# A change to a kernel

A Trainium2 kernel in Tile for eight cores. Each change is traced through the code before it is run; then its result is given, and at the end why.

## The inputs

From the reference program:

~~~python
kernel_name = 'mk_adaln_ffn_d1_seqx_r4_ec64cc'
~~~

The reference program's inputs, by name, type and shape, before any split over the cores:

~~~text
x: bfloat16 [64, 64, 1024]
cond_128: bfloat16 [64, 128]
fside_S_0: bfloat16 [64]
L0_cond_weight: bfloat16 [64, 16, 9]
L0_cond_c_weight: bfloat16 [64, 128]
L0_ffn_gate_w: bfloat16 [1025, 3]
L0_ffn_gate_b: bfloat16 [3]
L0_ffn_w1: bfloat16 [3, 1024, 1024]
L0_ffn_b1: bfloat16 [3, 1024]
L0_ffn_w2: bfloat16 [3, 1024, 1024]
L0_ffn_b2: bfloat16 [3, 1024]
~~~

## The kernel

This version passes the check below.

~~~python
import ml_dtypes
import numpy as np
from concourse import mybir, bass
from concourse.libnrt import TRN2_NUM_CORES_PER_NODE as NODE, PhysicalAddress, get_dma_mask_from_physical, logical_to_physical_core_id
from concourse.kernels.custom_comms.operand import DstId, remote_transfer
from concourse.kernels.custom_comms.mesh import tile_mesh_allgather_device
I32 = mybir.dt.int32
ET = mybir.EngineType
BF = mybir.dt.bfloat16
F32 = mybir.dt.float32
ALU = mybir.AluOpType
ACT = mybir.ActivationFunctionType
AX = mybir.AxisListType
def input_shard_spec():
    ax = ("core_a", "core_b", "hbm")
    return {"x": (ax, None, None), "cond_128": (ax, None)}
def consts():
    c = np.zeros((128, 200), np.float32)
    c[:, 0:128] = np.eye(128)
    c[:, 192:200] = 512 * np.arange(8)
    k = c[:, 128:192]
    g = np.arange(8) >= 2
    k[:8, 0:8] = np.arange(8) - np.array([6, 7] + [0] * 6)[:, None]
    k[:8, 8:16] = np.triu(np.ones((8, 8)), 1) * g[:, None] * g
    k[:8, 16:24] = g[:, None] == g
    k[:8, 36] = g
    k[:, 24:33] = [0, 0, 0, 2, 2, 2, 1, 1, 1]
    k[:8, 33] = np.arange(8)
    k[:, 34] = np.arange(128) % 64
    for r in range(4):
        k[32 * r + 8:32 * r + 11, 50:53] = np.eye(3)
    k[:, 38:46] = [2, 2, 4, 4, 6, 6, 8, 8]
    k[:, 46:50] = [1, 3, 5, 7]
    k[:, 56] = np.arange(128) // 16 % 2 == 0
    k[:, 57] = np.arange(128) // 16 % 2 == 1
    q = np.arange(128) % 32
    k[:, 58] = (q >= 4) & (q < 8)
    k[:, 59] = (q < 4) * 1.0 - k[:, 58]
    k[:, 60:64] = (q < 8)[:, None] & (q[:, None] % 4 == np.arange(4))
    return c.astype(ml_dtypes.bfloat16)
def cores(arm):
    lg = arm.logical % NODE
    ph = lambda q: logical_to_physical_core_id(q, arm.node_id_4, trn_type="TRN2")
    return lg % 8, ph(lg), lambda r: ph(lg - lg % 8 + r)
def kernel(tc, ins, outs):
    nc = tc.nc
    x, cond, cbias = ins["x"], ins["cond_128"], ins["fside_S_0"]
    cw, ccw = ins["L0_cond_weight"], ins["L0_cond_c_weight"]
    gw, gb = ins["L0_ffn_gate_w"], ins["L0_ffn_gate_b"]
    w1, b1, w2, b2 = ins["L0_ffn_w1"], ins["L0_ffn_b1"], ins["L0_ffn_w2"], ins["L0_ffn_b2"]
    out = outs[0]
    const_d = nc.inline_tensor(consts(), name="const_c")
    V = nc.vector
    OK = "the indices are computed in range"
    def load_regs(ap, eng, hi):
        return nc.values_load_multi_w_load_instructions(ap, engines=[eng], min_val=0, max_val=hi, skip_runtime_bounds_check_because=OK)[1]
    man = tc.manual_schedule(engines={ET.PE, ET.DVE, ET.Activation, ET.Pool})
    man.__enter__()
    man_sp = tc.manual_schedule(engines={ET.SP})
    man_sp.__enter__()
    with tc.sbuf_pool(name="cst", bufs=1) as cst, tc.sbuf_pool(name="wk", bufs=2) as wk:
        w1p_cm = tc.sbuf_pool(name="w1p", bufs=1)
        w1p = w1p_cm.__enter__()
        wn = cst.tile([64, 16, 9], BF, name="wn")
        nc.sync.dma_start(out=wn[:], in_=cw[:, :, :])
        cb = cst.tile([128, 200], BF, name="cb")
        nc.sync.dma_start(out=cb[:], in_=const_d[:])
        ident = cb[:, 0:128]
        xp = cst.tile([128, 4, 1040], BF, name="xp", tag="xp")
        warm = cst.tile([128, 512], BF, name="warm")
        V.memset(warm[:], 0.0)
        ones = cst.tile([128, 1], F32, name="ones")
        V.memset(ones[:], 1.0)
        V.memset(xp[:, :, 0:4], 0.0)
        V.memset(xp[:, :, 1028:1040], 0.0)
        hush = cst.tile([128, 2], F32, name="hush")
        nc.scalar.activation(hush[:, 0:1], ones[:], ACT.Exp)
        for p in range(4):
            nc.sync.dma_start(out=xp[:, p, 4:1028], in_=x[2 * p:2 * p + 2].rearrange("n c l -> (n c) l"))
        ccn = cst.tile([64, 128], BF, name="ccn")
        nc.gpsimd.dma_start(out=ccn[:], in_=ccw[:, :])
        cn = cst.tile([8, 128], BF, name="cn")
        nc.gpsimd.dma_start(out=cn[:], in_=cond[:, :])
        biasb = cst.tile([1, 64], BF, name="biasb")
        nc.gpsimd.dma_start(out=biasb[:], in_=cbias[:].unsqueeze(0))
        gwm = cst.tile([128, 8, 3], BF, name="gwm")
        nc.gpsimd.dma_start(out=gwm[:], in_=gw[0:1024, :].rearrange("(m s) e -> m s e", s=8))
        gwl = cst.tile([128, 3], BF, name="gwl")
        nc.gpsimd.dma_start(out=gwl[:], in_=gw[1024:1025, :].to_broadcast([128, 3]))
        gbb = cst.tile([128, 3], BF, name="gbb")
        nc.gpsimd.dma_start(out=gbb[:], in_=gb[:].unsqueeze(0).to_broadcast([128, 3]))
        W1 = [w1p.tile([128, 3, 8, 512], BF, name=f"w1_{hf}") for hf in range(2)]
        def load_w1(hf, e):
            nc.sync.dma_start(out=W1[hf][:, e], in_=w1[e, :, 512 * hf:512 * hf + 512].rearrange("(m s) f -> m s f", s=8))
        for e in range(3):
            load_w1(0, e)
        b1b = cst.tile([128, 3, 1024], BF, name="b1b")
        nc.sync.dma_start(out=b1b[:], in_=b1[:, :].unsqueeze(0).to_broadcast([128, 3, 1024]))
        load_w1(1, 0)
        load_w1(1, 1)
        gwp = cst.tile([128, 8, 32], BF, name="gwp")
        nc.gpsimd.memset(gwp[:], 0.0)
        nc.gpsimd.tensor_copy(gwp[:, :, 8:11], gwm[:])
        hT = cst.tile([128, 8, 8, 64], BF, name="hT", tag="hT")
        h0lo = cst.tile([128, 8, 8], BF, name="h0lo")
        h0f = cst.tile([128, 8, 8], F32, name="h0f")
        A = cst.tile([128, 8, 2], F32, name="A")
        ctx = cst.tile([128, 64], BF, name="ctx")
        ones1 = cst.tile([1, 128], BF, name="ones1")
        cTr = cst.tile([128, 4, 32], BF, name="cTr")
        sel = cst.tile([128, 4, 128], BF, name="sel", tag="at00")
        wr = cst.tile([128, 9, 64], BF, name="wr")
        hs = cst.tile([128, 8, 6, 64], BF, name="hs")
        info = cst.tile([8, 1], F32, name="info")
        inft = cst.tile([128, 24], BF, name="inft")
        infb = inft[0:8, :]
        ir = cst.tile([1, 3, 8], I32, name="ir")
        ip = cst.tile([1, 4, 2], I32, name="ip")
        lgh = cst.tile([128, 2, 8, 64], BF, name="lgh", tag="at01")
        lgs = cst.tile([128, 2, 8, 64], BF, name="lgs")
        pa_cm, pb_cm = tc.psum_pool(name="pa", bufs=1), tc.psum_pool(name="pb", bufs=1, side="right")
        pa, pb = pa_cm.__enter__(), pb_cm.__enter__()
        if True:
            T = [(pa if i >= 2 else pb).tile([128, 2, 512], F32, name=f"T{i}") for i in range(4)]
            wa, wb = T[2], T[3]
            def heat(n):
                for _ in range(n):
                    nc.tensor.matmul(T[1][:, 1, :], warm[:, 0:128], warm[:], start=True, stop=True)
            wm = cst.tile([64, 9, 2, 16], BF, name="wm")
            ck = cst.tile([128, 64], F32, name="ck")
            V.tensor_copy(ck[:], cb[:, 128:192])
            for c in range(2):
                V.tensor_scalar(out=wm[:, :, c, :], in0=wn[:].rearrange("o i k -> o k i"), scalar1=ck[0:64, 56 + c:57 + c], scalar2=None, op0=ALU.mult)
            heat(7)
            V.memset(cTr[:], 0.0)
            V.memset(ones1[:], 1.0)
            B = cst.tile([8, 3], F32, name="B")
            M = cst.tile([8, 3], F32, name="M")
            H = cst.tile([8, 2, 4], F32, name="H")
            Lo = cst.tile([8, 3], F32, name="Lo")
            V.memset(B[:], 0.0)
            V.memset(M[:, 0:1], 4.0)
            V.memset(M[:, 2:3], 5.0)
            V.memset(H[:], 0.0)
            od = cst.tile([8, 2, 3, 8], F32, name="od")
            V.memset(od[:], 0.0)
            V.memset(Lo[:], 0.0)
            V.memset(inft[:], 0.0)
            V.tensor_copy(infb[:, 17:18], ck[0:8, 33:34])
            V.tensor_copy(inft[:, 20:23], ck[:, 50:53])
            V.tensor_copy(sel[:], cb[:, 188:192].unsqueeze(2).to_broadcast([128, 4, 128]))
            nc.tensor.matmul(wb[:, 1, 0:64], ccn[:], ident[0:64, 0:64], start=True, stop=True)
            nc.tensor.matmul(wb[:, 1, 64:72], cn[:], ident[0:8, 0:8], start=True, stop=True)
            for k in range(9):
                for r in range(4):
                    ps = T[2 + k // 5][32 * r:32 * r + 32, 0, 64 * (k % 5):64 * (k % 5) + 64]
                    nc.tensor.matmul(ps, wm[:, 8 - k].rearrange("o c i -> o (c i)"), ident[0:64, 0:64], start=True, stop=True, skip_group_check=True, tile_position=(0, 32 * r))
            heat(1)
            V.tensor_copy(wr[:, 0:5, :], wa[:, 0, 0:320].rearrange("p (k c) -> p k c", c=64))
            nc.scalar.copy(wr[:, 5:9, :], wb[:, 0, 0:256].rearrange("p (k c) -> p k c", c=64))
            cwT = cst.tile([128, 64], BF, name="cwT")
            chi = cst.tile([128, 64], BF, name="chi")
            clo = cst.tile([128, 64], F32, name="clo")
            nc.scalar.copy(cwT[:], wb[:, 1, 0:64])
            for h in range(2):
                nc.scalar.copy(cTr[:, h:4:2, 0:8].rearrange("m i (g p) -> m i g p", g=2), wb[:, 1, 64:72].rearrange("m (p i) -> m i p", i=2).unsqueeze(2).to_broadcast([128, 2, 2, 4]))
            def context():
                cx = wa[:, 1, 0:64]
                nc.tensor.matmul(cx, cTr[:].rearrange("m r j -> m (r j)"), cwT[:], start=True, stop=False)
                nc.tensor.matmul(cx, ones1[:], biasb[:], start=False, stop=True)
                V.tensor_copy(chi[:], cx)
                V.tensor_scalar(out=clo[:], in0=cx, scalar1=ck[:, 58:59], scalar2=None, op0=ALU.mult)
                V.scalar_tensor_tensor(out=ctx[:], in0=chi[:], scalar=ck[:, 59:60], in1=clo[:], op0=ALU.mult, op1=ALU.add)
            for p in range(4):
                ps = T[2 * (p % 2):2 * (p % 2) + 2]
                for u in range(16):
                    if (p, u) == (0, 3):
                        context()
                    s0, s1 = max(0, u - 8), min(7, u)
                    for r in range(4):
                        nc.tensor.matmul(
                            ps[r // 2][:, r % 2, s0 * 32:(s1 + 1) * 32],
                            xp[32 * r:32 * r + 32, p, u:u + 1017:8],
                            wr[32 * r:32 * r + 32, 8 - u + s0:8 - u + s1 + 1, 32 * (r % 2):32 * (r % 2) + 32],
                            start=(u == 0), stop=False, skip_group_check=True)
                for r in range(4):
                    nc.tensor.matmul(ps[r // 2][:, r % 2, 0:256], sel[32 * r:32 * r + 32, p, :], ctx[32 * r:32 * r + 32, 32 * (r % 2):32 * (r % 2) + 32].unsqueeze(1).to_broadcast([32, 8, 32]), start=False, stop=True, skip_group_check=True)
                for n2 in range(2):
                    dst = hT[:, :, 2 * p + n2, :].rearrange("p s (h c) -> p h s c", h=2)
                    pv = ps[n2][:, :, 0:256].rearrange("p h (s c) -> p h s c", c=32)
                    if n2:
                        nc.scalar.copy(dst, pv)
                        nc.scalar.copy(h0f[:, 2 * p + 1, :], ps[1][:, 0, 0:256:32])
                        nc.scalar.copy(h0f[:, 2 * p, :], ps[0][:, 0, 0:256:32])
                    else:
                        V.tensor_copy(dst, pv)
                n = 2 * p
                junk = wk.tile([128, 8, 64], BF, name="junk", tag="t", bufs=3)
                for j, cs in enumerate((slice(0, 19), slice(19, 64))):
                    nc.scalar.activation(junk[:, :, cs], hT[:, :, n, cs], ACT.Abs, accum_out=A[:, n, j:j + 1])
                    V.tensor_reduce(out=A[:, n + 1, j:j + 1], in_=hT[:, :, n + 1, cs], op=ALU.add, axis=AX.XY, apply_absolute_value=True)
                nc.gpsimd.tensor_tensor(out=h0lo[:, n:n + 2, :], in0=h0f[:, n:n + 2, :], in1=hT[:, :, n:n + 2, 0].rearrange("p s n -> p n s"), op=ALU.subtract)
            g0, gs, RC, rows = T[2][0:8, 0, 256:259], T[2][0:8, 1, 256:258], T[3][0:8, 0, 256:262].rearrange("b (k e) -> b k e", k=2), T[3][0:1, 1, 256:280].rearrange("a (k b) -> a k b", k=3)
            zE = [T[0][:, 0, :], T[0][:, 1, :], T[1][:, 0, :]]
            logT = T[1][:, 1, :]
            todo = [(e, s) for e in range(3) for s in range(8)]
            def fill(n):
                for _ in range(min(n, len(todo))):
                    e, s = todo.pop(0)
                    nc.tensor.matmul(zE[e], hT[:, s, 0:2, :].rearrange("m n c -> m (n c)"), W1[0][:, e, s, :], start=(s == 0), stop=(s == 7), skip_group_check=True)
            fill(4)
            for s in range(8):
                nc.tensor.matmul(g0, hT[:, s, :, 0], gwm[:, s, :], start=(s == 0), stop=False, skip_group_check=True)
            for s in range(8):
                nc.tensor.matmul(g0, h0lo[:, :, s], gwm[:, s, :], start=False, stop=(s == 7), skip_group_check=True)
            for j in range(2):
                nc.tensor.matmul(gs[:, j:j + 1], A[:, :, j], ones[:], start=True, stop=True)
            for s in range(8):
                for g in (s % 4,):
                    nc.tensor.matmul(logT[32 * g:32 * g + 32, :], gwp[:, s, :], hT[:, s, :, :].rearrange("m n c -> m (n c)"), start=(s < 4), stop=(s >= 4), skip_group_check=True, tile_position=(0, 32 * g))
            fill(4)
            iota, tri, one8 = ck[0:8, 0:8], cb[0:8, 136:144], cb[0:8, 144:152]
            L = cst.tile([8, 3], F32, name="L")
            d = cst.tile([8, 8], F32, name="d")
            V.tensor_tensor(out=L[:], in0=g0, in1=gbb[0:8, :], op=ALU.add)
            V.tensor_scalar(out=d[:, 0:1], in0=gs[:, 0:1], scalar1=1.0 / (19 * 1024), scalar2=1e-8, op0=ALU.mult, op1=ALU.add)
            V.tensor_scalar(out=d[:, 1:2], in0=gs[:, 1:2], scalar1=1.0 / (45 * 1024), scalar2=None, op0=ALU.mult)
            V.tensor_scalar(out=L[:], in0=L[:], scalar1=d[:, 0:1], scalar2=None, op0=ALU.mult)
            V.reciprocal(d[:, 2:3], d[:, 0:1])
            V.scalar_tensor_tensor(out=L[:], in0=gwl[0:8, :], scalar=d[:, 1:2], in1=L[:], op0=ALU.mult, op1=ALU.add)
            V.tensor_tensor(out=info[:, 0:1], in0=d[:, 1:2], in1=d[:, 2:3], op=ALU.mult)
            Q = cst.tile([8, 3, 2], F32, name="Q")
            L0 = L[:, 0:1].to_broadcast([8, 2])
            V.tensor_tensor(out=Q[:, 0, :], in0=L0, in1=L[:, 1:3], op=ALU.is_ge)
            V.tensor_tensor(out=Q[:, 1:3, 0], in0=L0, in1=L[:, 1:3], op=ALU.is_lt)
            V.tensor_tensor(out=Q[:, 1, 1:2], in0=L[:, 1:2], in1=L[:, 2:3], op=ALU.is_ge)
            V.tensor_tensor(out=Q[:, 2, 1:2], in0=L[:, 1:2], in1=L[:, 2:3], op=ALU.is_lt)
            W = cst.tile([8, 3], F32, name="W")
            V.tensor_tensor(out=W[:], in0=Q[:, :, 0], in1=Q[:, :, 1], op=ALU.add)
            V.tensor_tensor(out=infb[:, 1:10].rearrange("b (k e) -> b k e", k=3), in0=W[:].unsqueeze(1).to_broadcast([8, 3, 3]),
                            in1=ck[0:8, 24:33].rearrange("b (k e) -> b k e", k=3), op=ALU.is_equal)
            X = infb[:, 1:4]
            nc.tensor.matmul(RC[:, 1, :], one8, X, start=True, stop=True)
            nc.tensor.matmul(RC[:, 0, :], tri, X, start=True, stop=True)
            fill(8)
            logS = wk.tile([128, 512], F32, name="logS", tag="zb", bufs=4)
            nc.scalar.copy(logS[:], logT)
            nc.scalar.copy(lgh[:, 0].rearrange("e n c -> e (n c)"), logS[:])
            nc.gpsimd.tensor_tensor(out=lgh[:, 1].rearrange("e n c -> e (n c)"), in0=logS[:], in1=lgh[:, 0].rearrange("e n c -> e (n c)"), op=ALU.subtract)
            V.tensor_copy(Lo[:, 1:2], X[:, 0:1])
            V.tensor_scalar(out=Lo[:, 0:1], in0=X[:, 0:1], scalar1=-1.0, scalar2=1.0, op0=ALU.mult, op1=ALU.add)
            lf = cst.tile([8, 3], F32, name="lf")
            lx = cst.tile([8, 3], F32, name="lx")
            t0 = cst.tile([8, 3], F32, name="t0")
            t1 = cst.tile([8, 3], F32, name="t1")
            V.tensor_tensor(out=od[:, 0], in0=RC[:, 1, :].unsqueeze(2).to_broadcast([8, 3, 8]), in1=ck[0:8, 38:46].unsqueeze(1).to_broadcast([8, 3, 8]), op=ALU.is_ge)
            V.tensor_tensor(out=od[:, 1, :, 0:4], in0=RC[:, 1, :].unsqueeze(2).to_broadcast([8, 3, 4]), in1=ck[0:8, 46:50].unsqueeze(1).to_broadcast([8, 3, 4]), op=ALU.is_equal)
            V.tensor_reduce(out=H[:, :, 1:4], in_=od[:], op=ALU.add, axis=AX.X)
            V.tensor_tensor(out=lf[:], in0=RC[:, 0, :], in1=H[:, 0, 1:4], op=ALU.is_equal)
            V.tensor_tensor(out=B[:, 1:3], in0=H[:, 0, 0:2], in1=H[:, 0, 1:3], op=ALU.add)
            V.tensor_scalar(out=M[:, 1:2], in0=H[:, 1, 1:2], scalar1=4.0, scalar2=None, op0=ALU.add)
            V.tensor_tensor(out=lx[:], in0=X, in1=lf[:], op=ALU.mult)
            V.tensor_tensor(out=t0[:], in0=RC[:, 0, :], in1=B[:], op=ALU.add)
            V.tensor_tensor(out=lf[:], in0=lf[:], in1=M[:], op=ALU.mult)
            V.scalar_tensor_tensor(out=t1[:], in0=H[:, 1, 1:4], scalar=1.0, in1=Lo[:], op0=ALU.subtract, op1=ALU.add)
            V.tensor_reduce(out=d[:, 3:4], in_=lx[:], op=ALU.add, axis=AX.X)
            V.tensor_tensor(out=t0[:], in0=t0[:], in1=lf[:], op=ALU.max)
            V.tensor_scalar(out=t1[:], in0=t1[:], scalar1=-1.0, scalar2=None, op0=ALU.mult)
            V.scalar_tensor_tensor(out=t0[:], in0=t0[:], scalar=ck[0:8, 36:37], in1=X, op0=ALU.mult, op1=ALU.mult)
            S = infb[:, 10:16].rearrange("b (k e) -> b k e", k=2)
            V.scalar_tensor_tensor(out=S[:, 0, :], in0=t1[:], scalar=d[:, 3:4], in1=Lo[:], op0=ALU.mult, op1=ALU.add)
            V.tensor_reduce(out=d[:, 4:5], in_=t0[:], op=ALU.add, axis=AX.X)
            V.tensor_tensor(out=t1[:], in0=X, in1=S[:, 0, :], op=ALU.add)
            oh = cst.tile([8, 2, 8], BF, name="oh")
            V.tensor_scalar(out=oh[:, 0, :], in0=iota, scalar1=d[:, 4:5], scalar2=None, op0=ALU.is_equal)
            V.tensor_scalar(out=oh[:, 1, :], in0=iota, scalar1=d[:, 4:5], scalar2=2.0, op0=ALU.is_equal, op1=ALU.mult)
            V.tensor_scalar(out=S[:, 1, :], in0=t1[:], scalar1=-1.0, scalar2=1.0, op0=ALU.mult, op1=ALU.add)
            nc.tensor.matmul(rows[:, 0, :], infb[:, 17:18], oh[:, 0, :], start=True, stop=True)
            for k in range(2):
                for e in range(1, 3):
                    nc.tensor.matmul(rows[:, 1 + k, :], S[:, k, e:e + 1], oh[:, e - 1, :], start=(e == 1), stop=(e == 2))
            fill(24)
            V.tensor_copy(ip[:], rows[:, 1:3, 0:8:2].rearrange("a k p -> a p k"))
            V.tensor_copy(ir[:], rows)
            rn = []
            for q in range(6):
                if q in (0, 2):
                    rn += load_regs(ir[0:1, 0, q:(6 if q else 2)], ET.DVE, 7)
                V.tensor_copy(hs[:, :, q, :], hT[:, :, bass.ds(rn[q], 1), :].rearrange("m s n c -> m s (n c)"))
            for q in range(6):
                V.tensor_copy(lgs[:, :, q, :], lgh[:, :, bass.ds(rn[q], 1), :].rearrange("e h n c -> e h (n c)"))
            V.tensor_copy(lgs[:, :, 6:8, :], lgh[:, :, 0:2, :])
            pk = ip[:].rearrange("a p k -> a (p k)")
            re = load_regs(pk[:, 0:2], ET.PE, 2)
            rd = load_regs(pk, ET.DVE, 2)
            rx = load_regs(ir[0:1, 2, 4:8], ET.DVE, 2)
            sx = load_regs(ir[0:1, 2, 4:8], ET.SP, 2)
            rs = load_regs(ir[0:1, 0, 0:6], ET.SP, 7)
            V.tensor_copy(infb[:, 0:1], info[:])
            V.tensor_tensor(out=infb[:, 16:17], in0=info[:, 0:1], in1=infb[:, 0:1], op=ALU.subtract)
            nc.scalar.copy(lgs[0:8, 0, :, :], oh[:, 0, :].unsqueeze(2).to_broadcast([8, 8, 64]))
        nat = lambda p: (hs, 2 * p) if p < 3 else (hT, 0)
        lhs = lambda p, s: nat(p)[0][:, s, nat(p)[1]:nat(p)[1] + 2, :].rearrange("m n c -> m (n c)")
        one = lambda ap: ap.rearrange("m a f -> m (a f)")
        b1m = cst.tile([128, 1536], BF, name="b1m")
        w1x, w2x, xr = {}, {}, {}
        W2 = [cst.tile([128, 3, 8, 512], BF, name=f"w2_{dh}") for dh in range(2)]
        b2b = cst.tile([128, 3, 1024], BF, name="b2b")
        def load_w1x(hf, p):
            w1x[hf, p] = w1p.tile([128, 8, 512], BF, name=f"w1x{hf}{p}", tag="w1x")
            V.tensor_copy(w1x[hf, p][:].unsqueeze(1), W1[hf][:, bass.ds(rx[2 * p - 3], 1), :, :])
        def load_w2(dh, e):
            nc.sync.dma_start(out=W2[dh][:, e], in_=w2[e, :, 512 * dh:512 * dh + 512].rearrange("(j p) d -> p j d", p=128))
        def load_w2x(dh, p):
            tag, w = (("hT", 512), ("xp", 520))[dh]
            w2x[dh, p] = cst.tile([128, 8, w], BF, name=f"w2x{dh}{p}", tag=tag)
            V.tensor_copy(w2x[dh, p][:, :, 0:512].unsqueeze(1), W2[dh][:, bass.ds(rx[2 * p - 3], 1), :, :])
        def load_xr(p):
            xr[p] = wk.tile([128, 1024], BF, name="xr", tag="xr", bufs=4)
            if p == 3:
                nc.sync.dma_start(out=xr[p][:], in_=x[0:2].rearrange("n c l -> (n c) l"))
            else:
                for h in range(2):
                    nc.sync.dma_start(out=xr[p][64 * h:64 * h + 64, :], in_=x[bass.ds(rs[2 * p + h], 1)].rearrange("n c l -> (n c) l"))
        def load_b1m(cs, src, r):
            for h in range(2):
                nc.sync.dma_start(out=b1m[64 * h:64 * h + 64, cs], in_=b1[bass.ds(sx[r + h], 1), src].to_broadcast([64, src.stop - src.start]))
        load_w1(1, 2)
        load_b1m(slice(0, 1024), slice(0, 1024), 0)
        load_b1m(slice(1024, 1536), slice(512, 1024), 2)
        for dh in range(2):
            for e in range(3):
                load_w2(dh, e)
        nc.sync.dma_start(out=b2b[:], in_=b2[:, :].unsqueeze(0).to_broadcast([128, 3, 1024]))
        zn = []
        for e in range(3):
            zn.append(wk.tile([128, 512], F32, name=f"zn{e}", tag="xr", bufs=4))
            nc.scalar.copy(zn[e][:], zE[e])
            nc.gpsimd.tensor_tensor(out=zn[e][:], in0=zn[e][:], in1=b1b[:, e, 0:512], op=ALU.add)
        pa_cm.__exit__(None, None, None)
        pb_cm.__exit__(None, None, None)
        pz_cm, po_cm = tc.psum_pool(name="pz", bufs=2), tc.psum_pool(name="po", bufs=2, side="right")
        pz, po = pz_cm.__enter__(), po_cm.__enter__()
        K = cst.tile([128, 4, 3], F32, name="K")
        C = cst.tile([128, 4, 2, 3], F32, name="C")
        C2 = cst.tile([128, 4, 2], F32, name="C2")
        ti = cst.tile([128, 4, 18], F32, name="ti")
        rowf = cst.tile([128, 4], F32, name="rowf")
        def gates_mm(pz):
            gt = pz.tile([128, 4, 32], F32, name="gt", bufs=1)
            for p in range(4):
                for h in range(2):
                    nc.tensor.matmul(gt[:, p, 0:23], lgs[:, h, 2 * p:2 * p + 2, :].rearrange("e i c -> e (i c)"), inft[:, 0:23], start=(h == 0), stop=(h == 1))
            return gt
        lg = cst.tile([128, 4, 3], F32, name="lg")
        t3 = cst.tile([128, 4, 3], F32, name="t3")
        mx = cst.tile([128, 4, 1], F32, name="mx")
        E = cst.tile([128, 4, 3], F32, name="E")
        bc3 = lambda a: a.to_broadcast([128, 4, 3])
        def gates_1(gt):
            V.tensor_copy(ti[:], gt[:, :, 0:18])
            V.tensor_tensor(out=lg[:], in0=gt[:, :, 20:23], in1=gbb[:].unsqueeze(1).to_broadcast([128, 4, 3]), op=ALU.add)
            V.scalar_tensor_tensor(out=rowf[:], in0=gt[:, :, 17], scalar=64.0, in1=ck[:, 34:35].to_broadcast([128, 4]), op0=ALU.mult, op1=ALU.add)
            V.tensor_tensor(out=ti[:, :, 0:1], in0=ti[:, :, 0:1], in1=ti[:, :, 16:17], op=ALU.add)
            V.tensor_tensor(out=t3[:], in0=gwl[:].unsqueeze(1).to_broadcast([128, 4, 3]), in1=bc3(ti[:, :, 0:1]), op=ALU.mult)
            V.tensor_tensor(out=lg[:], in0=lg[:], in1=t3[:], op=ALU.add)
            V.tensor_reduce(out=mx[:], in_=lg[:], op=ALU.max, axis=AX.X)
            V.tensor_tensor(out=lg[:], in0=lg[:], in1=bc3(mx[:]), op=ALU.subtract)
            nc.scalar.activation(E[:], lg[:], ACT.Exp)
            nc.scalar.activation(hush[:, 1:2], ones[:], ACT.Tanh)
        def gates_2():
            sc = cst.tile([128, 4, 8], F32, name="sc")
            c = lambda i: sc[:, :, i:i + 1]
            e = lambda i: E[:, :, i:i + 1]
            V.tensor_tensor(out=c(1), in0=e(0), in1=e(1), op=ALU.max)
            V.tensor_tensor(out=c(0), in0=e(0), in1=e(1), op=ALU.min)
            V.tensor_reduce(out=c(3), in_=E[:], op=ALU.add, axis=AX.X)
            V.tensor_tensor(out=c(2), in0=c(1), in1=e(2), op=ALU.min)
            V.tensor_tensor(out=c(4), in0=c(1), in1=e(2), op=ALU.max)
            V.reciprocal(c(3), c(3))
            V.tensor_tensor(out=c(5), in0=c(0), in1=c(2), op=ALU.max)
            V.tensor_tensor(out=sc[:, :, 4:6], in0=sc[:, :, 4:6], in1=c(3).to_broadcast([128, 4, 2]), op=ALU.mult)
            V.scalar_tensor_tensor(out=c(6), in0=c(4), scalar=1e-8, in1=c(5), op0=ALU.add, op1=ALU.add)
            V.reciprocal(c(6), c(6))
            V.tensor_tensor(out=sc[:, :, 4:6], in0=sc[:, :, 4:6], in1=c(6).to_broadcast([128, 4, 2]), op=ALU.mult)
            V.tensor_tensor(out=K[:], in0=ti[:, :, 4:7], in1=bc3(c(4)), op=ALU.mult)
            V.tensor_tensor(out=t3[:], in0=ti[:, :, 7:10], in1=bc3(c(5)), op=ALU.mult)
            V.tensor_tensor(out=K[:], in0=K[:], in1=t3[:], op=ALU.add)
            V.tensor_tensor(out=C[:], in0=ti[:, :, 10:16].rearrange("t p (k e) -> t p k e", k=2), in1=K[:].unsqueeze(2).to_broadcast([128, 4, 2, 3]), op=ALU.mult)
            V.tensor_scalar(out=C2[:], in0=C[:, :, :, 2], scalar1=0.5, scalar2=None, op0=ALU.mult)
        every = cst.tile([128, 8, 4], F32, name="every")
        rowi = cst.tile([128, 8, 4], I32, name="rowi")
        rowj = cst.tile([128, 2, 8], I32, name="rowj")
        rowl = cst.tile([128, 4, 4], I32, name="rowl")
        def share_rows():
            tile_mesh_allgather_device(tc, every[:], rowf[:], "R p f -> S p R f", replica_groups=[list(range(8))])
        def row_index():
            V.tensor_tensor(out=rowi[:], in0=every[:], in1=cb[:, 192:200].unsqueeze(2).to_broadcast([128, 8, 4]), op=ALU.add)
            for dh in range(2):
                V.tensor_scalar(out=rowj[:, dh], in0=rowi[:, :, 2], scalar1=2.0, scalar2=float(dh), op0=ALU.mult, op1=ALU.add)
            V.tensor_copy(rowl[:], rowi[:, 4:8, :])
        actT = {(p, k): cst.tile([128, 8, 128], BF, name=f"at{p}{k}", tag=f"at{p}{k}") for p in range(4) for k in range(2)}
        units = [(0, p, k) for p in range(3) for k in range(2)] + [(1, p, k) for p in (0, 2, 1, 3) for k in range(2)]
        zt, at = {}, {}
        mixed = lambda p, k: p >= 2 and k == 1
        def l1_mm(u):
            hf, p, k = u
            z = zt[u] = pz.tile([128, 512], F32, name="z", bufs=3)
            for s in range(8):
                st = dict(start=(s == 0), stop=(s == 7))
                if mixed(p, k):
                    st["skip_group_check"] = True
                    nc.tensor.matmul(z[0:64, :], lhs(p, s)[:, 0:64], one(W1[hf][:, bass.ds(re[2 * p + 1], 1), s, :]), **st)
                    nc.tensor.matmul(z[64:128, :], lhs(p, s)[:, 64:128], w1x[hf, p][:, s, :], **st)
                else:
                    nc.tensor.matmul(z[:], lhs(p, s), one(W1[hf][:, bass.ds(re[2 * p + k], 1), s, :]), **st)
        zbs = {}
        def l1_bias(u):
            hf, p, k = u
            f = slice(512 * hf, 512 * hf + 512)
            zb = zbs[u] = wk.tile([128, 512], F32, name="zb", tag="zb", bufs=4)
            bias = (b1m[:, f] if p == 2 else b1m[:, 1024:1536]) if mixed(p, k) else one(b1b[:, bass.ds(rd[2 * p + k], 1), f])
            V.tensor_tensor(out=zb[:], in0=zt[u][:], in1=bias, op=ALU.add)
        def acts(zb, use, p, ks, us):
            new = lambda name, bufs: wk.tile([128, 512], BF, name=name, bufs=bufs)
            s = []
            if 2 in use:
                t = new("t", 3)
                nc.scalar.activation(t[:], zb(2)[:], ACT.Tanh, scale=0.5)
                for k in ks:
                    s.append(new("s", 2))
                    V.tensor_scalar(out=s[-1][:], in0=t[:], scalar1=C2[:, p, k:k + 1], scalar2=C2[:, p, k:k + 1], op0=ALU.mult, op1=ALU.add)
                for b in s:
                    nc.gpsimd.tensor_tensor(out=b[:], in0=b[:], in1=zb(2)[:], op=ALU.mult)
            a = [new("af", LAG + 3) for _ in ks]
            for n, e in enumerate(x for x in use if x < 2):
                t = new("t", 3)
                nc.scalar.activation(t[:], zb(e)[:], ACT.Tanh if e == 0 else ACT.Gelu)
                for k, b in zip(ks, a):
                    c = C[:, p, k, e:e + 1]
                    if n:
                        V.scalar_tensor_tensor(out=b[:], in0=t[:], scalar=c, in1=b[:], op0=ALU.mult, op1=ALU.add)
                    else:
                        V.tensor_scalar(out=b[:], in0=t[:], scalar1=c, scalar2=None, op0=ALU.mult)
            for i, u in enumerate(us):
                if s:
                    nc.gpsimd.tensor_tensor(out=a[i][:], in0=a[i][:], in1=s[i][:], op=ALU.add)
                at[u] = a[i]
        def l1_act(u):
            hf, p, k = u
            acts(lambda e: zbs[u], {0: (0, 1), 1: (1, 2)}[k] if p < 2 else (0, 1, 2), p, [k], [u])
        def nat_act():
            acts(lambda e: zn[e], (0, 1, 2), 3, (0, 1), [(0, 3, 0), (0, 3, 1)])
        def l1_tr(u):
            hf, p, k = u
            tp = po.tile([128, 4, 128], BF, name="tp")
            for j in range(4):
                nc.tensor.transpose(tp[:, j, :], at[u][:, 128 * j:128 * j + 128], ident[:])
            nc.scalar.copy(actT[p, k][:, 4 * hf:4 * hf + 4, :], tp[:])
        xbs = {}
        def xbias(p, exs=(0, 1, 2)):
            if 0 in exs:
                xbs[p] = wk.tile([128, 1024], F32, name="xb")
            xb = xbs[p]
            for ex in exs:
                V.scalar_tensor_tensor(out=xb[:], in0=b2b[:, ex], scalar=K[:, p, ex:ex + 1], in1=xr[p][:] if ex == 0 else xb[:], op0=ALU.mult, op1=ALU.add)
        LAG = 4
        for i, u in enumerate(units):
            l1_mm(u)
            if i == 1:
                re += load_regs(pk[:, 2:8], ET.PE, 2)
            if i == 0:
                gt = gates_mm(pz)
                l1_bias(u)
                gates_1(gt)
            elif i == 1:
                l1_bias(u)
                gates_2()
                l1_act(units[0])
            else:
                if i == 2:
                    load_w1x(0, 2)
                l1_bias(u)
                l1_act(units[i - 1])
            if i == 6:
                load_w1x(1, 2)
                load_xr(0)
            if i == 10:
                load_w1x(1, 3)
            if i >= LAG:
                l1_tr(units[i - LAG])
            if i == 13:
                l1_tr(units[10])
        l1_act(units[-1])
        share_rows()
        xbias(0)
        w1p_cm.__exit__(None, None, None)
        man_sp.__exit__(None, None, None)
        rows = out[:, :, :].rearrange("n c l -> (n c) l")
        halves = rows.rearrange("b (h l) -> (b h) l", h=2)
        first = out[:, :, :].rearrange("(r q) c l -> (q c) r l", q=8)[0:128]
        with tc.sbuf_pool(name="rvp", bufs=1) as rvp:
            rv = [rvp.tile([128, 7, 1024], BF, name=f"rv{p}") for p in range(4)]
            with tc.collective(replica_groups=[list(range(8))], shared_outs=[t[:] for t in rv], sems=8) as cc:
                def send(p, dh, sl, sem, ob):
                    for arm in tc.SwitchCoreId([ET.Pool, ET.SP] if p >= 2 or dh else [ET.Pool], n=4 * NODE):
                        r, ps, of = cores(arm)
                        if r:
                            pa = PhysicalAddress.from_phys(of(0))
                            cc.remote_dma_fused([remote_transfer(dst_ids=[DstId(rid=pa.rid, pnc=pa.pnc)], dma_engine_mask=get_dma_mask_from_physical(ps, of(0)),
                                                                 remote_sem=sem.sem, src=ob[:, sl], dst=rv[p][:, r - 1, sl])])
                            continue
                        total = sum(bin(get_dma_mask_from_physical(of(q), ps)).count("1") for q in range(1, 8))
                        if (p, dh) == (0, 0):
                            cc.wait_entry_barrier(synchronizes=[ob[:, sl]])
                        if p < 2 and not dh:
                            continue
                        if p == 3:
                            own = {512: slice(0, 768), 768: slice(768, 1024)}.get(sl.start)
                            if own:
                                mark(nc.sync.dma_start(out=first[:, 0, own], in_=ob[:, own]))
                            cc.wait_inc(sem, total, acquire=[rv[p][:, :, sl]])
                            mark(nc.sync.dma_start(out=first[:, 1:8, sl], in_=rv[p][:, :, sl]))
                            continue
                        if p == 2:
                            view, index, w, n = halves, lambda q: rowj[:, dh, q:q + 1], sl, total
                        else:
                            view, index, w, n = rows, lambda q: rowi[:, q, p:p + 1], slice(0, 1024), 2 * total
                        scatter(view, index(0), ob[:, w])
                        cc.wait_inc(sem, n, acquire=[rv[p][:, :, w]])
                        mid = (5, 5, 4 + 2 * dh)[p]
                        for q in range(1, mid):
                            scatter(view, index(q), rv[p][:, q - 1, w])
                        for q in range(mid, 8):
                            for h in range(2):
                                mark(nc.sync.dma_start(out=rows[bass.ds(rr[h][(q - 4) * 4 + p], 64), w], in_=rv[p][64 * h:64 * h + 64, q - 1, w]))
                def scatter(view, index, data):
                    mark(nc.gpsimd.indirect_dma_start(view, bass.IndirectOffsetOnAxis(ap=index, axis=0), data, None))
                def mark(w):
                    tc.add_to_no_dep_group("rows", w.ins)
                    tc.declare_no_dep(w.ins, group="rows", reason="each rank, position and half writes rows of its own")
                late = units[11:] + [None] * 4 + [(0, 3, 0), None, (0, 3, 1)]
                def l1_late():
                    u = late.pop(0) if late else None
                    if u:
                        l1_tr(u)
                obs = {}
                pieces = [(p, 512 * dh, 512) for p in range(3) for dh in range(2)] + [(3, c0, 256) for c0 in range(0, 1024, 256)]
                for i, (p, c0, w) in enumerate(pieces):
                    dh, c, sl = c0 // 512, slice(c0 % 512, c0 % 512 + w), slice(c0, c0 + w)
                    xb = xbs[p]
                    if not c0:
                        obs[p] = wk.tile([128, 1024], BF, name="ob")
                    ob = obs[p]
                    o = po.tile([128, 512], F32, name="o")
                    for k in (1, 0) if p == 2 else (0, 1):
                        if k:
                            l1_late()
                        for j in range(8):
                            st = dict(start=(j == 0 and k == (p == 2)), stop=(j == 7 and k != (p == 2)), skip_group_check=True)
                            lower = one(W2[dh][:, bass.ds(re[2 * p + k], 1), j, c])
                            if not mixed(p, k):
                                nc.tensor.matmul(o[:, 0:w], actT[p, k][:, j, :], lower, **st)
                            else:
                                nc.tensor.matmul(o[0:64, 0:w], actT[p, k][:, j, 0:64], lower, **st)
                                nc.tensor.matmul(o[64:128, 0:w], actT[p, k][:, j, 64:128], w2x[dh, p][:, j, c], **st)
                    l1_late()
                    V.tensor_tensor(out=ob[:, sl], in0=o[:, 0:w], in1=xb[:, sl], op=ALU.add)
                    send(p, dh, sl, cc.sems[p if p < 2 else i - 2], ob)
                    if i == 0:
                        nat_act()
                        for q in range(1, 4):
                            load_xr(q)
                        row_index()
                        rr = [load_regs(rowl[64 * h:64 * h + 1, :, :].rearrange("a q p -> a (q p)"), ET.SP, 4096 - 64) for h in range(2)]
                    if p < 2 and dh:
                        xbias(p + 1)
                    if (p, dh) == (1, 0):
                        load_w2x(0, 2)
                        load_w2x(1, 2)
                    if (p, dh) == (2, 0):
                        load_w2x(0, 3)
                        xbias(3, (0, 1))
                    if (p, dh) == (2, 1):
                        xbias(3, (2,))
                    if (p, c0) == (3, 0):
                        load_w2x(1, 3)
        pz_cm.__exit__(None, None, None)
        po_cm.__exit__(None, None, None)
    man.__exit__(None, None, None)
~~~

## The check

Each version is built for the chip and then run in the instruction-level simulator with its race detector on. The run must end, and the outputs must be finite and agree with the reference within bounds. A version can fail by a data race, a semaphore race, a deadlock, NaN or inf, wrong values, a read of memory that it has not written, or a refusal by the build. The simulator fills memory that was never written with NaN and refuses most reads of bytes that still belong to an earlier tile. Tile gives a tile its slot at its first write; tiles of one tag take their slots in the order in which the code first writes them, while other ready work may be reordered; a deadlock over slots is found when the kernel is built.

## Change 1, to the kernel above

~~~diff
--- before.py
+++ after.py
@@ -128,9 +128,9 @@
                     nc.tensor.matmul(T[1][:, 1, :], warm[:, 0:128], warm[:], start=True, stop=True)
             wm = cst.tile([64, 9, 2, 16], BF, name="wm")
             ck = cst.tile([128, 64], F32, name="ck")
+            V.tensor_tensor(out=wm[:], in0=wn[:].rearrange("o i k -> o k i").unsqueeze(2).to_broadcast([64, 9, 2, 16]),
+                            in1=cb[0:64, 184:186].unsqueeze(1).unsqueeze(3).to_broadcast([64, 9, 2, 16]), op=ALU.mult)
             V.tensor_copy(ck[:], cb[:, 128:192])
-            for c in range(2):
-                V.tensor_scalar(out=wm[:, :, c, :], in0=wn[:].rearrange("o i k -> o k i"), scalar1=ck[0:64, 56 + c:57 + c], scalar2=None, op0=ALU.mult)
             heat(7)
             V.memset(cTr[:], 0.0)
             V.memset(ones1[:], 1.0)
@@ -152,9 +152,7 @@
             nc.tensor.matmul(wb[:, 1, 0:64], ccn[:], ident[0:64, 0:64], start=True, stop=True)
             nc.tensor.matmul(wb[:, 1, 64:72], cn[:], ident[0:8, 0:8], start=True, stop=True)
             for k in range(9):
-                for r in range(4):
-                    ps = T[2 + k // 5][32 * r:32 * r + 32, 0, 64 * (k % 5):64 * (k % 5) + 64]
-                    nc.tensor.matmul(ps, wm[:, 8 - k].rearrange("o c i -> o (c i)"), ident[0:64, 0:64], start=True, stop=True, skip_group_check=True, tile_position=(0, 32 * r))
+                nc.tensor.matmul(T[2 + k // 5][:, 0, 64 * (k % 5):64 * (k % 5) + 64], wm[:, 8 - k].rearrange("o c i -> o (c i)").unsqueeze(1).to_broadcast([64, 4, 32]), ident[0:64, 0:64], start=True, stop=True, skip_group_check=True)
             heat(1)
             V.tensor_copy(wr[:, 0:5, :], wa[:, 0, 0:320].rearrange("p (k c) -> p k c", c=64))
             nc.scalar.copy(wr[:, 5:9, :], wb[:, 0, 0:256].rearrange("p (k c) -> p k c", c=64))
~~~

### Trace

1. Hunks in order.
   - Hunk 1: the two `V.tensor_scalar` writes of `wm[:, :, c, :]` (scalar from `ck`) become one `V.tensor_tensor` over `[64, 9, 2, 16]`. It reads `wn` and `cb[0:64, 184:186]`, and sits ahead of the `ck` copy.
   - Hunk 2: for each `k`, four matmuls of 32 columns with `tile_position=(0, 32 * r)` become one. Its stationary operand is `wm[:, 8 - k]` broadcast to `[64, 4, 32]`, its output all 128 partitions of `T[2 + k // 5][:, 0, ...]`. No pool, tag, size or explicit semaphore changes.

2. Does column 184 hold the same mask? `ck` copies `cb[:, 128:192]`, so `ck[:, 56 + c]` is `cb[:, 184 + c]`. `k[:, 56]` and `k[:, 57]` are 0/1 by `np.arange(128) // 16 % 2`, exact in bf16. The values match.

3. Shapes of the new vector operands.
   - `wn` rearranged is `[64, 9, 16]` with steps 1 and 9. After `unsqueeze(2)` and the broadcast it is `[64, 9, 2, 16]` with steps 1, 0, 9.
   - The mask goes `[64, 2]` to `[64, 1, 2]` to `[64, 1, 2, 1]`, then `[64, 9, 2, 16]` with steps 0, 1, 0.
   - The output is contiguous, 288 elements.
   Is three free dimensions too many for this instruction? The Trainium skill's scalar-operand page describes the tensor-tensor layout as three 3-D patterns, and the partition count is carried apart from the steps. `C[:]` later uses `K[:].unsqueeze(2).to_broadcast([128, 4, 2, 3])`, with steps 3, 0, 1, which also needs three. The operands fit.

4. Is the vector access legal otherwise? Both inputs are SBUF starting at partition 0, so the two-quadrant hang condition is not met. The bf16 offset of 368 bytes is element aligned. Each product is a weight times 0 or 1, so bf16 output loses nothing. Last trip: k=8, c=1, i=15 reads `wn` element 15*9+8 = 143 of 144, in bounds.

5. Are the inputs written first? `wn` and `cb` come from the first two `nc.sync.dma_start` calls; Tile derives the waits from tile accesses. Moving the multiply before `V.tensor_copy(ck[:], cb[:, 128:192])` breaks nothing, since the multiply no longer reads `ck`. The next `ck` reader, `V.tensor_copy(infb[:, 17:18], ck[0:8, 33:34])`, stays after the copy.

6. Matmul values. Stationary column 32r + 16c + i is `wm[o, 8-k, c, i]`; against `ident[0:64, 0:64]` the output at (32r + 16c + i, n) is `wm[n, 8-k, c, i]`. The old four matmuls put exactly that in each quadrant r. Trips: k=0 writes `T[2]` columns 0:64; k=4 writes 256:320; k=5 writes `T[3]` columns 0:64; k=8 writes 192:256. The copies read 320 and 256 columns, all written.

7. Is K=64 with M=128 placed legally without `tile_position`? An earlier line, `nc.tensor.matmul(wb[:, 1, 0:64], ccn[:], ident[0:64, 0:64], ...)`, has a `[64, 128]` stationary and 128 output partitions, no position given. Geometry is the same.

8. Does `start=True` on every k spoil earlier columns? The first-matmul flag clears bits over the bank's quadrants, not data, and every group here is one matmul, so k=0..3 keep their data when k=4 starts. Later groups in those banks start again with u=0.

9. Bank conflicts: the outputs stay in bank 0 of `T[2]` and `T[3]`; `wb[:, 1, ...]` is another bank. `V.tensor_copy(wr[:, 0:5, :], wa...)` and `nc.scalar.copy(wr[:, 5:9, :], wb...)` depend on the matmuls by tile tracking. Fewer PE writers leaves the same dependency.

10. Could a stationary operand with a zero step and two free dimensions be refused? Other stationaries here are single-run patterns, so this form is new. The Trainium skill's SBUF page reports measured stationary reads with a later step beyond the first free dimension, so the encoding takes several. Every column is inside the 32-element row, and 128 columns is the array width. The fast-weight-load note gives a column-step range but states nothing on a zero outer step; no printed line refuses it.

11. Weighing: values, bits, ordering and vector operands all match the old result. The riskiest new access is the broadcast stationary operand; its 4 by 32 shape gives the 128 columns the output needs. A pass is forecast, with a builder refusal of that operand as the residual risk.

Verdict before the run: it passes the check (chance of passing: 80 in 100).

### Result

The version was refused by the build.

~~~text
AssertionError: matmul: the stationary operand (lhsT) lowers to [[288, 64], [0, 4], [1, 32]], which must be a [K, M] pattern with exactly one free dimension (got 3 dims including the partition dim); slice or rearrange lhsT so its free dims merge (the compiler back end: "RHS AP can only have one free dimension")
~~~

## Trying a fix

The message refuses the stationary operand of the merged matmul. In `[[288, 64], [0, 4], [1, 32]]`, 288 is the row length of `wm` (9*2*16) over 64 partitions; `unsqueeze(1).to_broadcast([64, 4, 32])` adds the pair of step 0 and count 4; 32 contiguous columns follow. Step 0 cannot merge with step 1, so two free dimensions remain where one is allowed. Step 10 named this risk but forecast acceptance. A repair that keeps one matmul per `k` can supply 128 stored, contiguous columns per `k`, which need 9*4*32*2 = 2304 bytes. The printed tiles come to about 212640 of about 212800 bytes per partition, so a new slot would not fit. The 3072-byte `b1m` tile is first written much later, so its slot can hold the copies first. No other stationary operand has a broadcast.

~~~diff
--- before.py
+++ after.py
@@ -131,4 +131,6 @@
             V.tensor_tensor(out=wm[:], in0=wn[:].rearrange("o i k -> o k i").unsqueeze(2).to_broadcast([64, 9, 2, 16]),
                             in1=cb[0:64, 184:186].unsqueeze(1).unsqueeze(3).to_broadcast([64, 9, 2, 16]), op=ALU.mult)
+            wm4 = cst.tile([128, 9, 4, 32], BF, name="wm4", tag="b1m")
+            V.tensor_copy(wm4[0:64], wm[:].rearrange("o k c i -> o k (c i)").unsqueeze(2).to_broadcast([64, 9, 4, 32]))
             V.tensor_copy(ck[:], cb[:, 128:192])
             heat(7)
@@ -153,5 +155,5 @@
             nc.tensor.matmul(wb[:, 1, 64:72], cn[:], ident[0:8, 0:8], start=True, stop=True)
             for k in range(9):
-                nc.tensor.matmul(T[2 + k // 5][:, 0, 64 * (k % 5):64 * (k % 5) + 64], wm[:, 8 - k].rearrange("o c i -> o (c i)").unsqueeze(1).to_broadcast([64, 4, 32]), ident[0:64, 0:64], start=True, stop=True, skip_group_check=True)
+                nc.tensor.matmul(T[2 + k // 5][:, 0, 64 * (k % 5):64 * (k % 5) + 64], wm4[0:64, 8 - k].rearrange("o r j -> o (r j)"), ident[0:64, 0:64], start=True, stop=True, skip_group_check=True)
             heat(1)
             V.tensor_copy(wr[:, 0:5, :], wa[:, 0, 0:320].rearrange("p (k c) -> p k c", c=64))
@@ -301,5 +303,5 @@
         lhs = lambda p, s: nat(p)[0][:, s, nat(p)[1]:nat(p)[1] + 2, :].rearrange("m n c -> m (n c)")
         one = lambda ap: ap.rearrange("m a f -> m (a f)")
-        b1m = cst.tile([128, 1536], BF, name="b1m")
+        b1m = cst.tile([128, 1536], BF, name="b1m", tag="b1m")
         w1x, w2x, xr = {}, {}, {}
         W2 = [cst.tile([128, 3, 8, 512], BF, name=f"w2_{dh}") for dh in range(2)]
~~~

`wm4[0:64, 8 - k]` merges to one run of 128 columns, so the refusal goes and each quadrant receives the same values. The shared slot stays 3072 bytes and adds no space. The first `b1m` DMA waits for the nine matmuls, which need only earlier loads, so no cycle forms. The copy has three free dimensions. The remaining risk is a later fault that the refusal hid, and it is small. Chance of passing: 90 in 100.

The patched version passed the check.

The run confirms that `wm4` clears the refusal, that its slot sharing with `b1m` builds, and that the single four-dim multiply passes too. It cures the fault and keeps one matmul per `k`. It costs one added `V.tensor_copy` and makes the first `b1m` DMA wait for those matmuls. No run tested a separate slot, and the patched version was not run on a chip.

## Why change 1 failed

The deciding rule comes from the message: outside the DoubleRow perf modes, a matmul's stationary operand must lower to the partition dim and exactly one free dim. Two free dims of count above 1 merge only when the outer step equals the extent of the inner run, and a broadcast's step never does here. The pattern's shape does not depend on `k`, so the assertion arises at the first trip. Before the change, each matmul took one contiguous tap, and the four matmuls per `k`, with outputs at partitions `32 * r:32 * r + 32`, made the copies across quadrants.

On a chip. The build refuses this version, so no program exists and nothing reaches a chip.

The trace in hindsight. Step 10 went wrong. It asked the right question, whether "a stationary operand with a zero step and two free dimensions" could be refused, then closed it with the measured stationary reads and "no printed line refuses it". Those measurements tell where the chip reads for a later step of one row; they are no evidence that the builder accepts a zero-step dim in lhsT.

The printed code gave a sign. Every other stationary operand has exactly one free dim: contiguous, strided as in `xp[32 * r:32 * r + 32, p, u:u + 1017:8]`, or flattened as in `cTr[:].rearrange("m r j -> m (r j)")`. Multi-dim patterns and broadcasts such as `ctx[...].unsqueeze(1).to_broadcast([32, 8, 32])` stand only on the moving side.

Step 7 compared with `ccn[:]`, whose stationary has one free dim; "Geometry is the same" holds for the 64 by 128 size only.

Step 3 held: the patched version keeps the single multiply over `[64, 9, 2, 16]` and passes.

To carry over. When a change broadcasts or reshapes a matmul's stationary operand outside the DoubleRow perf modes, write out its [step, count] pairs and check that the free dims merge into one; a zero-step dim of count above 1 outside a longer run does not, even where the same form is accepted as a moving operand.
